# A change to a kernel

A Trainium2 kernel in Tile. Each change is traced through the code before it is run; then its result is given, and at the end why.

## The kernel

This version passes the check below.

~~~python
from contextlib import ExitStack
import concourse.bass as bass
import concourse.tile as tile
from concourse import mybir
from concourse.bass import ts
from concourse.masks import make_identity
from concourse._compat import with_exitstack
F32 = mybir.dt.float32
I32 = mybir.dt.int32
U32 = mybir.dt.uint32
AF = mybir.ActivationFunctionType
ALU = mybir.AluOpType
AX = mybir.AxisListType
PSUM = bass.MemoryType.PSUM
P = 128
ALPHA = 1.702
LIMIT = 7.0
EPS = 1e-5
TOP_K = 4
GELU_TOP = 6.9999529
SLOTS = 3
REASON = "the experts of blocks and slots are ordered by their numbers"
@with_exitstack
def kernel_body(
    ctx: ExitStack,
    tc: tile.TileContext,
    x: bass.AP,
    kv: bass.AP,
    g_xattn: bass.AP,
    g_ffn: bass.AP,
    norm_w: bass.AP,
    gate_w: bass.AP,
    gate_b: bass.AP,
    w1: bass.AP,
    b1: bass.AP,
    w2: bass.AP,
    b2: bass.AP,
    out: bass.AP,
):
    nc = tc.nc
    B, D, N = x.shape
    E, _, HC, _, I = w1.shape
    H = N
    IC = I // P
    DC = D // P
    NCH = N // P
    NT = B * DC
    T = NT * P
    K = TOP_K
    MAXB = T * K // P + E
    ROWS = E * NT + 2
    assert MAXB <= P
    out_rows = out.rearrange("b d n -> (b d) n")
    const = ctx.enter_context(tc.tile_pool(name="const", bufs=1))
    ring = ctx.enter_context(tc.tile_pool(name="ring", bufs=1))
    one = ctx.enter_context(tc.tile_pool(name="one", bufs=1))
    ps_h = ctx.enter_context(tc.tile_pool(name="ps_h", bufs=4, space=PSUM))
    ps_y = ctx.enter_context(tc.tile_pool(name="ps_y", bufs=2, space=PSUM))
    ps_t = ctx.enter_context(tc.tile_pool(name="ps_t", bufs=2, space=PSUM))
    t_rows = tc.dram_tile([T, H], F32, name="t_rows")
    table = tc.dram_tile([ROWS * P, 2], F32, name="table")
    others = tc.dram_tile([(E + 1) * P, 1], F32, name="others")
    bias_rows = tc.dram_tile([E, 3, I], F32, name="bias_rows")
    w1r = ring.tile([P, SLOTS, HC, 2, I], F32, name="w1r")
    w2r = ring.tile([P, SLOTS, IC, H], F32, name="w2r")
    br = ring.tile([P, SLOTS, 3, I], F32, name="br")
    assert H == I
    gx_raw = const.tile([P, 1], F32, name="gx_raw")
    gf_raw = const.tile([P, 1], F32, name="gf_raw")
    nc.scalar.dma_start(out=gx_raw, in_=g_xattn.partition_broadcast(P))
    nc.scalar.dma_start(out=gf_raw, in_=g_ffn.partition_broadcast(P))
    nw = const.tile([P, HC], F32, name="nw")
    nc.scalar.dma_start(out=nw, in_=norm_w)
    gw = const.tile([P, HC, E], F32, name="gw")
    nc.scalar.dma_start(out=gw, in_=gate_w)
    b1s = const.tile([P, E, 2, IC], F32, name="b1s")
    nc.scalar.dma_start(out=b1s, in_=b1)
    nc.scalar.dma_start(out=bias_rows[:, 2, :], in_=b2)
    gbc = const.tile([E, 1], F32, name="gbc")
    nc.scalar.dma_start(out=gbc, in_=gate_b.unsqueeze(1))
    ident = const.tile([P, P], F32, name="ident")
    make_identity(nc, ident)
    ones = const.tile([P, P], F32, name="ones")
    nc.gpsimd.memset(ones, 1.0)
    ahead = const.tile([P, P], F32, name="ahead")
    nc.gpsimd.affine_select(
        out=ahead,
        in_=ones,
        pattern=[[1, P]],
        compare_op=ALU.is_gt,
        fill=0.0,
        base=0,
        channel_multiplier=-1,
    )
    eps = const.tile([P, 1], F32, name="eps")
    nc.gpsimd.memset(eps, EPS)
    eps2 = const.tile([P, 1], F32, name="eps2")
    nc.gpsimd.memset(eps2, EPS * EPS)
    upto = const.tile([P, P], F32, name="upto")
    nc.gpsimd.iota(
        upto, [[1, P]], base=0, channel_multiplier=0,
        allow_small_or_imprecise_dtypes=True,
    )
    part = const.tile([P, 1], F32, name="part")
    nc.gpsimd.iota(
        part, [[0, 1]], base=0, channel_multiplier=1,
        allow_small_or_imprecise_dtypes=True,
    )
    tok = const.tile([P, NT], F32, name="tok")
    nc.gpsimd.iota(
        tok, [[P, NT]], base=0, channel_multiplier=1,
        allow_small_or_imprecise_dtypes=True,
    )
    steps = const.tile([P, NT - 1], F32, name="steps")
    nc.gpsimd.iota(
        steps, [[P, NT - 1]], base=P, channel_multiplier=0,
        allow_small_or_imprecise_dtypes=True,
    )
    laps = const.tile([P, E // SLOTS], F32, name="laps")
    nc.gpsimd.iota(
        laps, [[SLOTS, E // SLOTS]], base=SLOTS, channel_multiplier=0,
        allow_small_or_imprecise_dtypes=True,
    )
    ebase = const.tile([P, E], F32, name="ebase")
    nc.gpsimd.iota(
        ebase, [[T, E]], base=0, channel_multiplier=0,
        allow_small_or_imprecise_dtypes=True,
    )
    upper = const.tile([P, E, E], F32, name="upper")
    nc.gpsimd.memset(upper, 1.0)
    nc.gpsimd.affine_select(
        out=upper,
        in_=upper,
        pattern=[[1, E], [-1, E]],
        compare_op=ALU.is_ge,
        fill=0.0,
        base=0,
        channel_multiplier=0,
    )
    empty = const.tile([P, ROWS], F32, name="empty")
    nc.gpsimd.memset(empty, 0.0)
    for h in range(2):
        nc.gpsimd.dma_start(
            out=table.rearrange("(h p r) c -> h p (r c)", h=2, p=P)[h], in_=empty
        )
    nc.gpsimd.dma_start(
        out=others.rearrange("(e s) o -> e (s o)", s=P), in_=upto[0 : E + 1]
    )
    gx = const.tile([P, 1], F32, name="gx")
    nc.scalar.activation(gx, gx_raw, AF.Tanh)
    gf = const.tile([P, 1], F32, name="gf")
    nc.scalar.activation(gf, gf_raw, AF.Tanh)
    taken = [
        const.tile([P, DC, E], F32, name=f"taken{b}") for b in range(B + 1)
    ]
    nc.gpsimd.memset(taken[0], 0.0)
    nc.vector.tensor_scalar(
        b1s[:, :, 1, :], b1s[:, :, 1, :], 1.0, None, ALU.add
    )
    def load_hidden(e, slot, **kw):
        return nc.sync.dma_start(
            out=w1r[:, bass.ds(slot, 1)],
            in_=w1[bass.ds(e, 1)].rearrange("o p c s i -> p o c s i"),
            **kw,
        )
    def load_output(e, slot, **kw):
        return [
            nc.sync.dma_start(
                out=w2r[:, bass.ds(slot, 1)],
                in_=w2[bass.ds(e, 1)].rearrange("o p c h -> p o c h"),
                **kw,
            ),
            nc.sync.dma_start(
                out=br[:, bass.ds(slot, 1)].rearrange("p o s i -> p (o s i)"),
                in_=bias_rows[bass.ds(e, 1)]
                .rearrange("o s i -> (o s i)")
                .partition_broadcast(P),
                **kw,
            ),
        ]
    with tc.tile_pool(name="att", bufs=2) as ap:
        xs, kvs = {}, {}
        def load(b):
            xs[b] = ap.tile([P, DC, N], F32, tag="x", name=f"xs{b}", bufs=4)
            nc.sync.dma_start(
                out=xs[b], in_=x[b].rearrange("(c p) n -> p c n", p=P)
            )
            kvs[b] = ap.tile([P, DC, N], F32, tag="kv", name=f"kv{b}", bufs=3)
            nc.sync.dma_start(
                out=kvs[b], in_=kv[b].rearrange("(c p) n -> p c n", p=P)
            )
        load(0)
        load(1)
        pb1 = ps_t.tile([P, P], F32, tag="t", name="pb1")
        nc.tensor.transpose(pb1, b1s.rearrange("p e s c -> p (e s c)"), ident)
        b1t = ap.tile([P, P], F32, tag="b1t", name="b1t", bufs=1)
        nc.vector.tensor_copy(b1t, pb1)
        nc.sync.dma_start(
            out=bias_rows[:, 0:2, :].rearrange("e s (c i) -> e (s c) i", i=P),
            in_=b1t,
        )
        def stats(b, kind):
            mv = ap.tile([P, DC, 2], F32, tag=f"mv{kind}", name=f"mv{kind}_{b}", bufs=3)
            for c in range(DC):
                st = ap.tile([P, 6], F32, tag="st", name=f"st{kind}_{b}_{c}", bufs=3)
                nc.vector.bn_stats(st, xs[b][:, c, :])
                nc.vector.bn_aggr(mv[:, c, :], st)
            return mv
        def first_norm(b):
            mv = stats(b, 1)
            sd = ap.tile([P, DC], F32, tag="sd1", name=f"sd1_{b}")
            nc.scalar.activation(sd, mv[:, :, 1], AF.Sqrt, bias=eps)
            rs = ap.tile([P, DC], F32, tag="rs1", name=f"rs1_{b}")
            nc.vector.reciprocal(rs, sd)
            q = ap.tile([P, DC, N], F32, tag="q", name=f"q{b}")
            for c in range(DC):
                nc.vector.tensor_scalar(
                    q[:, c, :],
                    xs[b][:, c, :],
                    mv[:, c, 0:1],
                    rs[:, c : c + 1],
                    ALU.subtract,
                    ALU.mult,
                )
            return q
        def scores(b, q):
            kvT = ap.tile([P, NCH, D], F32, tag="kvT", name=f"kvT{b}")
            for n0 in range(0, NCH, 2):
                pt = ps_t.tile([P, 2, D], F32, tag="t", name=f"pkv{b}_{n0}")
                for k in range(2):
                    for c in range(DC):
                        nc.tensor.transpose(
                            pt[:, k, ts(c, P)], kvs[b][:, c, ts(n0 + k, P)], ident
                        )
                nc.scalar.copy(kvT[:, n0 : n0 + 2, :], pt)
            sc = ap.tile([P, NCH, N], F32, tag="sc", name=f"sc{b}")
            for n in range(NCH):
                ps = ps_h.tile([P, N], F32, tag="h", name=f"psc{b}_{n}")
                for c in range(DC):
                    nc.tensor.matmul(
                        ps,
                        q[:, c, ts(n, P)],
                        kvs[b][:, c, :],
                        start=(c == 0),
                        stop=(c == DC - 1),
                    )
                nc.scalar.activation(sc[:, n, :], ps, AF.Sigmoid, scale=D**-0.5)
            return kvT, sc
        def attend(b, kvT, sc):
            for c in range(DC):
                po = ps_y.tile([P, N], F32, tag="y", name=f"pav{b}_{c}")
                for n in range(NCH):
                    nc.tensor.matmul(
                        po,
                        kvT[:, n, ts(c, P)],
                        sc[:, n, :],
                        start=(n == 0),
                        stop=(n == NCH - 1),
                    )
                nc.vector.scalar_tensor_tensor(
                    xs[b][:, c, :], po, gx, xs[b][:, c, :], ALU.mult, ALU.add
                )
        us, lgs = {}, {}
        def second_norm(b):
            mv = stats(b, 2)
            sd = ap.tile([P, 2, DC], F32, tag="sd2", name=f"sd2_{b}")
            nc.scalar.activation(sd[:, 0, :], mv[:, :, 1], AF.Sqrt, bias=eps)
            nc.scalar.activation(
                sd[:, 1, :], mv[:, :, 1], AF.Sqrt, bias=eps2, scale=1.0 + EPS
            )
            rs = ap.tile([P, 2, DC], F32, tag="rs2", name=f"rs2_{b}")
            nc.vector.reciprocal(rs, sd)
            mr = ap.tile([P, 2, DC], F32, tag="mr", name=f"mr_{b}")
            nc.vector.scalar_tensor_tensor(
                mr,
                mv[:, :, 0].unsqueeze(1).to_broadcast([P, 2, DC]),
                -1.0,
                rs,
                ALU.mult,
                ALU.mult,
            )
            us[b] = ap.tile([P, DC, H], F32, tag="u", name=f"u{b}")
            for c in range(DC):
                nc.scalar.activation(
                    us[b][:, c, :],
                    xs[b][:, c, :],
                    AF.Identity,
                    bias=mr[:, 1, c : c + 1],
                    scale=rs[:, 1, c : c + 1],
                )
                nc.sync.dma_start(
                    out=t_rows[ts(b * DC + c, P), :], in_=us[b][:, c, :]
                )
            ss = ap.tile([P, 2, DC], F32, tag="ss", name=f"ss{b}")
            nc.vector.tensor_scalar(ss[:, 0, :], rs[:, 0, :], gf, 1.0, ALU.mult, ALU.add)
            nc.vector.tensor_scalar(ss[:, 1, :], mr[:, 0, :], gf, None, ALU.mult)
            for c in range(DC):
                nc.scalar.activation(
                    xs[b][:, c, :],
                    xs[b][:, c, :],
                    AF.Identity,
                    bias=ss[:, 1, c : c + 1],
                    scale=ss[:, 0, c : c + 1],
                )
                nc.scalar.dma_start(
                    out=out_rows[ts(b * DC + c, P), :], in_=xs[b][:, c, :]
                )
        def logits(b):
            tT = ap.tile([P, HC, D], F32, tag="tT", name=f"tT{b}", bufs=1)
            for c in range(DC):
                pt = ps_t.tile([P, HC, P], F32, tag="t", name=f"ptT{b}_{c}")
                for k in range(HC):
                    nc.tensor.transpose(pt[:, k, :], us[b][:, c, ts(k, P)], ident)
                nc.vector.tensor_tensor(
                    tT[:, :, ts(c, P)],
                    pt,
                    nw.unsqueeze(2).to_broadcast([P, HC, P]),
                    ALU.mult,
                )
            pl = ps_y.tile([E, D], F32, tag="y", name=f"pl{b}")
            for k in range(HC):
                nc.tensor.matmul(
                    pl, gw[:, k, :], tT[:, k, :], start=(k == 0), stop=(k == HC - 1)
                )
            lT = ap.tile([E, D], F32, tag="lT", name=f"lT{b}")
            nc.vector.tensor_scalar(lT, pl, gbc, None, ALU.add)
            plt = ps_t.tile([P, DC, E], F32, tag="t", name=f"plt{b}")
            for c in range(DC):
                nc.tensor.transpose(plt[:, c, :], lT[:, ts(c, P)], ident[0:E, 0:E])
            lgs[b] = ap.tile([P, DC, E], F32, tag="lg", name=f"lg{b}")
            nc.vector.tensor_copy(lgs[b], plt)
        def pass_over(mask, pe):
            at = ap.tile([P, DC, E], F32, tag="at", name="at", bufs=1)
            nc.vector.tensor_tensor(
                at, ebase.unsqueeze(1).to_broadcast([P, DC, E]), pe, ALU.subtract
            )
            nc.vector.tensor_tensor(
                at, at, tok[:, 0:DC].unsqueeze(2).to_broadcast([P, DC, E]), ALU.add
            )
            skip = ap.tile([P, DC, E], F32, tag="skip", name="skip", bufs=1)
            nc.vector.tensor_scalar(skip, at, P - 0.5, None, ALU.is_gt)
            nc.vector.tensor_tensor(skip, skip, mask, ALU.add)
            nc.vector.scalar_tensor_tensor(
                at, skip, float(2 * E * P), at, ALU.mult, ALU.add
            )
            nc.vector.scalar_tensor_tensor(
                at,
                ebase.unsqueeze(1).to_broadcast([P, DC, E]),
                float(P) / T,
                at,
                ALU.mult,
                ALU.add,
            )
            ati = ap.tile([P, DC * E], I32, tag="ati", name="ati", bufs=1)
            nc.vector.tensor_copy(ati, at.rearrange("p c e -> p (c e)"))
            return ati
        def lay(ati, which):
            for j in which:
                put = nc.gpsimd.indirect_dma_start(
                    out=others,
                    out_offset=bass.IndirectOffsetOnAxis(ap=ati[:, j : j + 1], axis=0),
                    in_=tok[:, j // E : j // E + 1],
                    in_offset=None,
                    bounds_check=E * P - 1,
                    oob_is_err=False,
                )
                for other in laid:
                    tc.declare_no_dep(
                        put.ins, other.ins, reason="each place is written once"
                    )
                laid.append(put)
        picks = {}
        def pick(b):
            lg = lgs.pop(b)
            top = ap.tile([P, DC, 8], F32, tag="top", name=f"top{b}")
            idx = ap.tile([P, DC, 8], U32, tag="idx", name=f"idx{b}")
            for c in range(DC):
                nc.vector.max(top[:, c, :], lg[:, c, :])
                nc.vector.max_index(idx[:, c, :], top[:, c, :], lg[:, c, :])
            idf = ap.tile([P, DC, K], F32, tag="idf", name=f"idf{b}")
            nc.vector.tensor_copy(idf, idx[:, :, 0:K])
            sel = ap.tile([P, DC, K, E], F32, tag="sel", name=f"sel{b}")
            nc.vector.tensor_tensor(
                sel,
                upto[:, 0:E].unsqueeze(1).unsqueeze(1).to_broadcast([P, DC, K, E]),
                idf.unsqueeze(3).to_broadcast([P, DC, K, E]),
                ALU.is_equal,
            )
            mask = ap.tile([P, DC, E], F32, tag="mask", name=f"mask{b}")
            nc.vector.tensor_reduce(
                mask, sel.rearrange("p c k e -> p c e k"), AX.X, ALU.add
            )
            nc.vector.tensor_tensor(
                taken[b][:, 1, :], taken[b][:, 0, :], mask[:, 0, :], ALU.add
            )
            nc.vector.tensor_tensor(
                taken[b + 1][:, 0, :], taken[b][:, 1, :], mask[:, 1, :], ALU.add
            )
            picks[b] = top, sel, mask
        def place(b):
            top, sel, mask = picks.pop(b)
            pp = ps_y.tile([P, DC, E], F32, tag="y", name=f"pp{b}")
            nc.tensor.matmul(pp, ahead, mask, start=True, stop=False)
            nc.tensor.matmul(pp, ones, taken[b], start=False, stop=True)
            pe = ap.tile([P, DC, E], F32, tag="pe", name=f"pe{b}")
            nc.vector.tensor_tensor(
                pe, pp, ebase.unsqueeze(1).to_broadcast([P, DC, E]), ALU.add
            )
            ws = ap.tile([P, DC, K, E], F32, tag="ws", name=f"ws{b}")
            nc.vector.tensor_tensor(
                ws, sel, pe.unsqueeze(2).to_broadcast([P, DC, K, E]), ALU.mult
            )
            slot = ap.tile([P, DC * K], F32, tag="slot", name=f"slot{b}")
            nc.vector.tensor_reduce(
                slot, ws.rearrange("p c k e -> p (c k) e"), AX.X, ALU.add
            )
            sloti = ap.tile([P, DC * K], I32, tag="sloti", name=f"sloti{b}", bufs=B)
            nc.vector.tensor_copy(sloti, slot)
            if b == 0:
                spots.append(pass_over(mask, pe))
            ex = ap.tile([P, DC, K], F32, tag="ex", name=f"ex{b}")
            nc.vector.tensor_tensor(
                ex,
                top[:, :, 0:K],
                top[:, :, 0:1].to_broadcast([P, DC, K]),
                ALU.subtract,
            )
            nc.scalar.activation(ex, ex, AF.Exp)
            sm = ap.tile([P, DC], F32, tag="sm", name=f"sm{b}")
            nc.vector.tensor_reduce(sm, ex, AX.X, ALU.add)
            nc.vector.reciprocal(sm, sm)
            pair = ap.tile([P, DC, K, 2], F32, tag="pair", name=f"pair{b}", bufs=B)
            nc.vector.scalar_tensor_tensor(
                pair[:, :, :, 1],
                ex,
                gf,
                sm.unsqueeze(2).to_broadcast([P, DC, K]),
                ALU.mult,
                ALU.mult,
            )
            nc.vector.tensor_copy(
                pair[:, :, :, 0],
                tok[:, ts(b, DC)].unsqueeze(2).to_broadcast([P, DC, K]),
            )
            for c in range(DC):
                for k in range(K):
                    j = c * K + k
                    put = nc.gpsimd.indirect_dma_start(
                        out=table,
                        out_offset=bass.IndirectOffsetOnAxis(
                            ap=sloti[:, j : j + 1], axis=0
                        ),
                        in_=pair[:, c, k, :],
                        in_offset=None,
                    )
                    for other in puts:
                        tc.declare_no_dep(
                            put.ins, other.ins, reason="each slot is written once"
                        )
                    puts.append(put)
            if 0 < b < B - 1:
                n = -(-DC * E // (B - 2))
                lay(spots[0], range((b - 1) * n, min(b * n, DC * E)))
        puts, laid, spots = [], [], []
        made, held = {}, {}
        made[0] = first_norm(0)
        for b in range(B):
            if b + 2 < B:
                load(b + 2)
            if b == 2:
                for e in range(SLOTS):
                    load_hidden(e, e)
                    load_output(e, e)
            held[b] = scores(b, made.pop(b))
            if b + 1 < B:
                made[b + 1] = first_norm(b + 1)
            if b > 2:
                place(b - 3)
            if b > 0:
                attend(b - 1, *held.pop(b - 1))
                second_norm(b - 1)
            if b > 1:
                logits(b - 2)
                pick(b - 2)
        place(B - 3)
        attend(B - 1, *held.pop(B - 1))
        second_norm(B - 1)
        logits(B - 2)
        pick(B - 2)
        place(B - 2)
        logits(B - 1)
        pick(B - 1)
        place(B - 1)
    moe = ctx.enter_context(tc.tile_pool(name="moe", bufs=2))
    def small(name, *shape, dtype=F32):
        return one.tile(list(shape), dtype, name=name)
    pcnt = ps_y.tile([P, E], F32, tag="y", name="pcnt")
    nc.tensor.matmul(pcnt, ones, taken[B][:, 0, :], start=True, stop=True)
    cnt = small("cnt", P, E)
    nc.vector.tensor_copy(cnt, pcnt)
    over = small("over", P, E, NT - 1)
    nc.vector.tensor_tensor(
        over,
        cnt.unsqueeze(2).to_broadcast([P, E, NT - 1]),
        steps.unsqueeze(1).to_broadcast([P, E, NT - 1]),
        ALU.is_gt,
    )
    nb = small("nb", P, E)
    nc.vector.tensor_reduce(nb, over, AX.X, ALU.add)
    nc.vector.tensor_scalar(nb, nb, 1.0, None, ALU.add)
    run = small("run", P, E, E)
    nc.vector.tensor_tensor(
        run, upper, nb.unsqueeze(1).to_broadcast([P, E, E]), ALU.mult
    )
    ends = small("ends", P, E)
    nc.vector.tensor_reduce(ends, run, AX.X, ALU.add)
    past = small("past", P, MAXB, E)
    nc.vector.tensor_tensor(
        past[0:1],
        ends[0:1].unsqueeze(1).to_broadcast([1, MAXB, E]),
        upto[0:1, 0:MAXB].unsqueeze(2).to_broadcast([1, MAXB, E]),
        ALU.is_le,
    )
    erow = small("erow", P, MAXB)
    nc.vector.tensor_reduce(erow[0:1], past[0:1], AX.X, ALU.add)
    nc.vector.tensor_scalar(erow[0:1], erow[0:1], float(E - 1), None, ALU.min)
    meta = small("meta", P, 4, MAXB, dtype=I32)
    rowf = small("rowf", P, 3, MAXB)
    turns = small("turns", P, MAXB)
    whole = small("whole", P, MAXB, E // SLOTS)
    nc.vector.tensor_tensor(
        whole[0:1],
        erow[0:1].unsqueeze(2).to_broadcast([1, MAXB, E // SLOTS]),
        laps[0:1].unsqueeze(1).to_broadcast([1, MAXB, E // SLOTS]),
        ALU.is_ge,
    )
    nc.vector.tensor_reduce(turns[0:1], whole[0:1], AX.X, ALU.add)
    nc.vector.scalar_tensor_tensor(
        turns[0:1], turns[0:1], -float(SLOTS), erow[0:1], ALU.mult, ALU.add
    )
    nc.vector.tensor_copy(meta[0:1, 0, :], turns[0:1])
    nc.vector.memset(meta[0:1, 1:4, 0:1], 0)
    nc.vector.tensor_tensor(
        rowf[0:1, 0, 1:MAXB], erow[0:1, 1:MAXB], erow[0:1, 0 : MAXB - 1], ALU.is_gt
    )
    nc.vector.scalar_tensor_tensor(
        rowf[0:1, 1, 1:MAXB],
        erow[0:1, 0 : MAXB - 1],
        float(E - SLOTS) - 0.5,
        rowf[0:1, 0, 1:MAXB],
        ALU.is_lt,
        ALU.mult,
    )
    nc.vector.tensor_scalar(
        rowf[0:1, 2, 1:MAXB],
        erow[0:1, 0 : MAXB - 1],
        float(SLOTS),
        float(E - 1),
        ALU.add,
        ALU.min,
    )
    nc.vector.tensor_copy(meta[0:1, 1:3, 1:MAXB], rowf[0:1, 1:3, 1:MAXB])
    nc.vector.tensor_copy(meta[0:1, 3, 1:MAXB], meta[0:1, 0, 0 : MAXB - 1])
    pb_ = small("pastp", P, E)
    nc.vector.tensor_scalar(pb_, ends, part, None, ALU.is_le)
    ecol = small("ecol", P, 1)
    nc.vector.tensor_reduce(ecol, pb_, AX.X, ALU.add)
    nc.vector.tensor_tensor(pb_, pb_, nb, ALU.mult)
    jcol = small("jcol", P, 1)
    nc.vector.tensor_reduce(jcol, pb_, AX.X, ALU.add)
    nc.vector.tensor_tensor(jcol, part, jcol, ALU.subtract)
    mine = small("mine", P, E)
    nc.vector.tensor_scalar(mine, upto[:, 0:E], ecol, None, ALU.is_equal)
    lim = small("lim", P, E)
    nc.vector.tensor_tensor(lim, mine, cnt, ALU.mult)
    limc = small("limc", P, 1)
    nc.vector.tensor_reduce(limc, lim, AX.X, ALU.add)
    nc.vector.scalar_tensor_tensor(limc, jcol, -float(P), limc, ALU.mult, ALU.add)
    rowc = small("rowc", P, 1)
    nc.vector.scalar_tensor_tensor(rowc, ecol, float(NT), jcol, ALU.mult, ALU.add)
    nc.vector.tensor_scalar(rowc, rowc, float(E * NT), None, ALU.min)
    rowi = small("rowi", P, 1, dtype=I32)
    nc.vector.tensor_copy(rowi, rowc)
    got = small("got", P, P, 2)
    nc.gpsimd.indirect_dma_start(
        out=got[0:MAXB].rearrange("p s c -> p (s c)"),
        out_offset=None,
        in_=table.rearrange("(r s) c -> r (s c)", s=P),
        in_offset=bass.IndirectOffsetOnAxis(ap=rowi[0:MAXB, :], axis=0),
    )
    ecoli = small("ecoli", P, 1, dtype=I32)
    nc.vector.tensor_copy(ecoli, ecol)
    pad = small("pad", P, P)
    nc.gpsimd.indirect_dma_start(
        out=pad[0:MAXB],
        out_offset=None,
        in_=others.rearrange("(e s) o -> e (s o)", s=P),
        in_offset=bass.IndirectOffsetOnAxis(ap=ecoli[0:MAXB, :], axis=0),
    )
    first = small("first", P, 1)
    nc.vector.tensor_scalar(first, jcol, 0.5, None, ALU.is_lt)
    nc.vector.tensor_tensor(pad[0:MAXB], pad[0:MAXB], upto[0:MAXB], ALU.subtract)
    nc.vector.scalar_tensor_tensor(
        pad[0:MAXB], pad[0:MAXB], first[0:MAXB], upto[0:MAXB], ALU.mult, ALU.add
    )
    full = small("full", P, P)
    nc.vector.tensor_scalar(full[0:MAXB], upto[0:MAXB], limc[0:MAXB], None, ALU.is_lt)
    ids = small("ids", P, P)
    nc.vector.tensor_tensor(ids[0:MAXB], got[0:MAXB, :, 0], pad[0:MAXB], ALU.subtract)
    nc.vector.tensor_tensor(ids[0:MAXB], ids[0:MAXB], full[0:MAXB], ALU.mult)
    nc.vector.tensor_tensor(ids[0:MAXB], ids[0:MAXB], pad[0:MAXB], ALU.add)
    gts = small("gts", P, P)
    nc.vector.tensor_tensor(gts[0:MAXB], got[0:MAXB, :, 1], full[0:MAXB], ALU.mult)
    pid = ps_t.tile([P, 2, P], F32, tag="t", name="pid")
    nc.tensor.transpose(pid[:, 0, 0:MAXB], ids[0:MAXB], ident[0:MAXB, 0:MAXB])
    nc.tensor.transpose(pid[:, 1, 0:MAXB], gts[0:MAXB], ident[0:MAXB, 0:MAXB])
    idsT = small("idsT", P, MAXB, dtype=I32)
    nc.vector.tensor_copy(idsT, pid[:, 0, 0:MAXB])
    gtsT = small("gtsT", P, MAXB)
    nc.vector.tensor_copy(gtsT, pid[:, 1, 0:MAXB])
    pe_at, dve_at, loads = {}, {}, {}
    def read(engine, r, b, top):
        return nc.values_load(
            meta[0:1, r, b : b + 1],
            engines=[engine],
            min_val=0,
            max_val=top,
            skip_runtime_bounds_check_because="the block table clamps its values",
        )
    ET = mybir.EngineType
    xgs, xTs, acts = {}, {}, {}
    def fetch(b):
        xg = moe.tile([P, H], F32, tag="xg", name=f"xg{b}", bufs=3)
        nc.gpsimd.indirect_dma_start(
            out=xg,
            out_offset=None,
            in_=t_rows,
            in_offset=bass.IndirectOffsetOnAxis(ap=idsT[:, b : b + 1], axis=0),
        )
        xgs[b] = xg
    def turn(b):
        px = ps_t.tile([P, HC, P], F32, tag="t", name=f"px{b}")
        xg = xgs.pop(b)
        for k in range(HC):
            nc.tensor.transpose(px[:, k, :], xg[:, ts(k, P)], ident)
        xT = moe.tile([P, HC, P], F32, tag="xT", name=f"xT{b}")
        nc.vector.tensor_tensor(
            xT, px, nw.unsqueeze(2).to_broadcast([P, HC, P]), ALU.mult
        )
        xTs[b] = xT
    last = {}
    def loaded(key, b, ins):
        for earlier in loads.get(key, {}).values():
            tc.declare_no_dep(ins.ins, earlier.ins, reason=REASON)
        loads.setdefault(key, {})[b] = ins
    def behind(key, b, ins):
        for step, load in loads.get(key, {}).items():
            if step != b - SLOTS + 1:
                tc.declare_no_dep(ins.ins, load.ins, reason=REASON)
        load = loads.get(key, {}).get(b - SLOTS + 1)
        if load is not None:
            tc.add_manual_dep(
                ins.ins,
                load.ins.name,
                mybir.DependencyInfo(
                    mybir.DependencyClass.Sync, mybir.DependencyReason.DATA
                ),
                reason=REASON,
            )
    def refill_hidden(b):
        go = read(ET.SP, 1, b, 1)
        e = read(ET.SP, 2, b, E - 1)
        s = read(ET.SP, 3, b, SLOTS - 1)
        loaded("w1", b, load_hidden(e, s, cond=go))
        last[b] = go, e, s
    def refill_output(b):
        go, e, s = last.pop(b)
        lw, lb = load_output(e, s, cond=go)
        loaded("w2", b, lw)
        loaded("b", b, lb)
    def hidden(b):
        s = read(ET.PE, 0, b, SLOTS - 1)
        halves = []
        xT = xTs.pop(b)
        for h in range(2):
            ph = ps_h.tile([P, I], F32, tag="h", name=f"ph{b}_{h}")
            for k in range(HC):
                m = nc.tensor.matmul(
                    ph,
                    xT[:, k, :],
                    w1r[:, bass.ds(s, 1), k, h, :].rearrange("p o i -> p (o i)"),
                    start=(k == 0),
                    stop=(k == HC - 1),
                )
                behind("w1", b, m)
            halves.append(ph)
            if h == 0 and b > 0:
                flip(b - 1)
        d = read(ET.DVE, 0, b, SLOTS - 1)
        bias = [
            br[:, bass.ds(d, 1), h, :].rearrange("p o i -> p (o i)") for h in range(3)
        ]
        ga = moe.tile([P, I], F32, tag="ga", name=f"ga{b}")
        behind("b", b, nc.vector.tensor_tensor(ga, halves[0], bias[0], ALU.add))
        gl = moe.tile([P, I], F32, tag="gl", name=f"gl{b}")
        nc.scalar.activation(gl, ga, AF.Gelu_apprx_sigmoid)
        v = moe.tile([P, I], F32, tag="v", name=f"v{b}")
        behind("b", b, nc.vector.tensor_tensor(v, halves[1], bias[1], ALU.add))
        nc.vector.tensor_scalar(v, v, 1.0 + LIMIT, 1.0 - LIMIT, ALU.min, ALU.max)
        act = moe.tile([P, I], F32, tag="act", name=f"act{b}")
        nc.vector.scalar_tensor_tensor(act, gl, GELU_TOP, v, ALU.min, ALU.mult)
        acts[b] = act, s, bias[2]
    def flip(b):
        act, s, bias = acts.pop(b)
        pa = ps_t.tile([P, IC, P], F32, tag="t", name=f"pa{b}")
        for k in range(IC):
            nc.tensor.transpose(pa[:, k, :], act[:, ts(k, P)], ident)
        aT = moe.tile([P, IC, P], F32, tag="aT", name=f"aT{b}")
        nc.scalar.copy(aT, pa)
        acts[b] = aT, s, bias
    def combine(b):
        aT, s, bias = acts.pop(b)
        py = ps_y.tile([P, H], F32, tag="y", name=f"py{b}")
        for k in range(IC):
            m = nc.tensor.matmul(
                py,
                aT[:, k, :],
                w2r[:, bass.ds(s, 1), k, :].rearrange("p o i -> p (o i)"),
                start=(k == 0),
                stop=(k == IC - 1),
            )
            behind("w2", b, m)
        yb = moe.tile([P, H], F32, tag="yb", name=f"yb{b}")
        behind("b", b, nc.vector.tensor_tensor(yb, py, bias, ALU.add))
        y = moe.tile([P, H], F32, tag="yo", name=f"yo{b}", bufs=3)
        nc.scalar.activation(y, yb, AF.Copy, scale=gtsT[:, b : b + 1])
        nc.gpsimd.indirect_dma_start(
            out=out_rows,
            out_offset=bass.IndirectOffsetOnAxis(ap=idsT[:, b : b + 1], axis=0),
            in_=y,
            in_offset=None,
            compute_op=ALU.add,
        )
    with tc.manual_schedule():
        fetch(0)
        fetch(1)
        turn(0)
        for b in range(MAXB):
            if b + 2 < MAXB:
                fetch(b + 2)
            if b > 0:
                refill_hidden(b)
            hidden(b)
            if b + 1 < MAXB:
                turn(b + 1)
            if b > 0:
                combine(b - 1)
                refill_output(b)
        flip(MAXB - 1)
        combine(MAXB - 1)
_INS = [
    "x",
    "ctx_2048",
    "g_xattn",
    "g_ffn",
    "L0_ffn_norm_w",
    "L0_ffn_gate_w",
    "L0_ffn_gate_b",
    "L0_ffn_w1",
    "L0_ffn_b1",
    "L0_ffn_w2",
    "L0_ffn_b2",
]
def _laid_out(name, a):
    if name == "L0_ffn_norm_w":
        return a.reshape(-1, P).T
    if name == "L0_ffn_gate_w":
        return a.reshape(a.shape[0], -1, P).transpose(2, 1, 0)
    if name == "L0_ffn_w1":
        e, o, h = a.shape
        return a.reshape(e, o // 2, 2, h // P, P).transpose(0, 4, 3, 2, 1)
    if name == "L0_ffn_b1":
        e, o = a.shape
        return a.reshape(e, o // 2 // P, P, 2).transpose(2, 0, 3, 1)
    if name == "L0_ffn_w2":
        e, d, i = a.shape
        return a.reshape(e, d, i // P, P).transpose(0, 3, 2, 1)
    return a
def kernel(**inputs):
    import numpy as _np
    import concourse.bacc as _bacc
    import concourse.tile as _tile
    from concourse import mybir as _mybir
    from concourse.bass_utils import run_bass_kernel_spmd as _run
    nc = _bacc.Bacc("TRN2", target_bir_lowering=False, num_devices=1)
    arrays, args = {}, []
    for name in _INS:
        a = _np.ascontiguousarray(_laid_out(name, _np.asarray(inputs[name])))
        arrays[f"in_{name}_dram"] = a
        args.append(
            nc.dram_tensor(
                f"in_{name}_dram", a.shape, _mybir.dt.from_np(a.dtype), kind="ExternalInput"
            ).ap()
        )
    shape = inputs["x"].shape
    o = nc.dram_tensor("out_0_dram", shape, F32, kind="ExternalOutput").ap()
    with _tile.TileContext(nc) as tc:
        kernel_body(tc, *args, o)
    r = _run(nc, [arrays], core_ids=[0])
    return r.results[0]["out_0_dram"]
~~~

## The check

Each version is built for the chip and then run in the instruction-level simulator with its race detector on. The run must end, and the outputs must be finite and agree with the reference within bounds. A version can fail by a data race, a semaphore race, a deadlock, NaN or inf, wrong values, a read of memory that it has not written, or a refusal by the build. The simulator fills memory that was never written with NaN and refuses most reads of bytes that still belong to an earlier tile. Tile gives a tile its slot at its first write; tiles of one tag take their slots in the order in which the code first writes them, while other ready work may be reordered; a deadlock over slots is found when the kernel is built.

## Change 1, to the kernel above

~~~diff
--- before.py
+++ after.py
@@ -561,6 +561,8 @@
     )
     nc.vector.tensor_copy(meta[0:1, 1:3, 1:MAXB], rowf[0:1, 1:3, 1:MAXB])
     nc.vector.tensor_copy(meta[0:1, 3, 1:MAXB], meta[0:1, 0, 0 : MAXB - 1])
+    toti = small("toti", P, 1, dtype=I32)
+    nc.vector.tensor_copy(toti[0:1], ends[0:1, E - 1 : E])
     pb_ = small("pastp", P, E)
     nc.vector.tensor_scalar(pb_, ends, part, None, ALU.is_le)
     ecol = small("ecol", P, 1)
@@ -678,7 +680,7 @@
         lw, lb = load_output(e, s, cond=go)
         loaded("w2", b, lw)
         loaded("b", b, lb)
-    def hidden(b):
+    def hidden(b, held):
         s = read(ET.PE, 0, b, SLOTS - 1)
         halves = []
         xT = xTs.pop(b)
@@ -694,7 +696,7 @@
                 )
                 behind("w1", b, m)
             halves.append(ph)
-            if h == 0 and b > 0:
+            if h == 0 and held:
                 flip(b - 1)
         d = read(ET.DVE, 0, b, SLOTS - 1)
         bias = [
@@ -742,22 +744,44 @@
             compute_op=ALU.add,
         )
     with tc.manual_schedule():
-        fetch(0)
-        fetch(1)
-        turn(0)
-        for b in range(MAXB):
-            if b + 2 < MAXB:
-                fetch(b + 2)
-            if b > 0:
-                refill_hidden(b)
-            hidden(b)
+        used = nc.values_load(
+            toti[0:1, 0:1],
+            min_val=E,
+            max_val=MAXB,
+            skip_runtime_bounds_check_because="the block table clamps its values",
+        )
+        def start(b):
+            fetch(b)
             if b + 1 < MAXB:
-                turn(b + 1)
-            if b > 0:
-                combine(b - 1)
-                refill_output(b)
-        flip(MAXB - 1)
-        combine(MAXB - 1)
+                fetch(b + 1)
+            turn(b)
+        def blocks(b0, b1, more):
+            for b in range(b0, b1):
+                if b + 2 < b1:
+                    fetch(b + 2)
+                if b > 0:
+                    refill_hidden(b)
+                hidden(b, b > b0)
+                if b + 1 < b1:
+                    turn(b + 1)
+                if b > b0:
+                    combine(b - 1)
+                if b > 0:
+                    refill_output(b)
+            if more:
+                start(b1)
+            flip(b1 - 1)
+            combine(b1 - 1)
+        def rest(b0):
+            if b0 == MAXB:
+                return
+            b1 = min(b0 + 4, MAXB)
+            with tc.If(used > b0):
+                blocks(b0, b1, b1 < MAXB)
+                rest(b1)
+        start(0)
+        blocks(0, 72, True)
+        rest(72)
 _INS = [
     "x",
     "ctx_2048",
~~~

### Trace

1. The diff, hunk by hunk.
- Hunk 1: new tile `toti` [P,1] I32 in pool `one`; partition 0 gets `ends[0:1, E-1:E]`.
- Hunks 2 and 3: `hidden(b, held)`; `flip(b-1)` now runs only when `held`. Touches tags `act`, `aT` and PSUM tag `t`.
- Hunk 4: `used` is loaded from `toti`. The loop becomes `start(0)`, `blocks(0,72,True)`, then nested `tc.If(used > b0)` groups of 4. Touches tags `xg` (bufs 3), `xT`, `act`, `aT` (bufs 2), `ps_t`, `ps_h`, `ps_y`, the rings `w1r`, `w2r`, `br`, and the manual edges in `behind`.

2. Sizes. The shapes are not printed. `pb1` is [P,P] from `b1s` as `(e s c)`, so E·2·IC = 128. `pt` [P,HC,P] fp32 fits one bank, so HC ≤ 4; IC = 4 gives E = 16. `pick` uses `mask[:,0]` and `mask[:,1]`, so DC = 2. MAXB = 4·NT + E = 8B + 16. B = 8 gives NT = 16, T = 2048 and MAXB = 80, the likeliest reading. Groups are then [72,76) and [76,80), and `rest(80)` returns.

3. `toti`. It is written by VectorE before `values_load` reads `toti[0:1,0:1]`, the same element. `ends[E-1]` is the sum of all `nb`, an exact small integer. Is it inside [E, MAXB]? Each `nb` ≥ 1, so it is at least 16. Each nb ≤ cnt/128 + 1, so the sum is at most 64 + 16 = 80. With 8192 picks over 16 experts, the sum of ceilings is typically near 72, so the first branch can go either way.

4. Are skipped blocks empty? For partition b ≥ used, every `ends` ≤ b, so `ecol` = E, `mine` = 0 and `limc` = −128·jcol ≤ 0. Then `full` = 0 and `gts` = 0. Such a block scatters y = 0 with add. Skipping it leaves `out` unchanged, and blocks b < used always run, because group b0 runs when used > b0.

5. Fetch and turn counts. `start(0)`: fetch 0, fetch 1, turn 0. In `blocks(0,72)`, b = 0 fetches 2, b = 69 fetches 71, and b = 70 and 71 fetch none. Turns run 1..71. `start(72)` fetches 72 and 73 and turns 72. In group [72,76), b = 72 fetches 74, b = 73 fetches 75, and turns run 73..75. `start(76)` fetches 76 and 77 and turns 76. The last group fetches 78 and 79, with `more` False. Every block is fetched and turned once, and every `pop` from the dictionaries finds its key.

6. Flip and combine. At b = b0 of a later group `held` is False and `combine(b-1)` is skipped. The previous group's tail already ran `flip(b1-1)` and `combine(b1-1)`. For b = 71: hidden(71) flips 70, then combine(70), refill_output(71), start(72), flip(71), combine(71). Each block is flipped and combined once.

7. Slots across the branch. At `If(used > 72)` the live tiles are xg73 and xT72; xg72 was freed by turn(72). Inside, xg74 and xg75 need two slots besides xg73, which is 3 of 3. xT73 is written after hidden(72), using 2 of 2. In the tail, xT72 is written after hidden(71) has read xT71, then pa71 follows px72 in tag `t`. No slot cycle follows from the printed lines. xg73 and xT72 are written outside the branch and last read inside it. When the branch is skipped they are never read, and nothing after the branch allocates those tags. The same holds for xg77 and xT76 one level down. How the builder releases a tile whose last reader is inside a branch is not printed.

8. Ring logic. `refill_*(b)` loads expert erow[b-1]+3 into the slot of erow[b-1] when the expert changes at b. Is refill_output(72) still after the last read of that slot? The readers are combine(71) on `w2r` and `br`, and hidden(71) on `br`. Both precede the branch in code, and refill_output(72) follows hidden(72) inside it. The write-after-read edge from a load to earlier readers is never removed: `loaded` drops only load-to-load edges, and `behind` drops only reader-to-load edges. The order is unchanged.

9. The read-after-write edges. A load at step b is first needed at block b+2, since every expert has at least one block. `behind` keeps only the edge to step b−2. In the old loop, for w1, block b's matmuls wait on load b−2, and earlier loads are covered by earlier matmuls on TensorE. The Trainium skill, "PSUM — Partial Sum Buffer", states that matmuls start and complete in program order. In the new code, hidden(72) and hidden(73) depend on loads 70 and 71, outside the branch. hidden(74) depends on load 72, inside. hidden(76) and hidden(77) depend on loads 74 and 75, in the enclosing branch body, which has certainly run. No reader depends on a load in a skipped block: every edge points to the same or an enclosing scope.

10. combine(71) moved after refill_output(71). In the old order combine(b) followed refill_output(b) as well (combine(b−1) ran in trip b, after refill_output(b−1)). `loads["w2"]` holds steps up to 71. The edge to 69 is kept, and 70 and 71 are dropped. Load 71, when `go` = 1, writes the slot of erow[70], which differs from the slot of erow[71] = erow[70]+1. Load 70 writes the slot of erow[69], with erow[70] = erow[69]+1 and erow[71] at most erow[69]+2, so it is another slot mod 3. These accesses are disjoint.

11. Do skipped refills starve a live block? A load in a skipped block b ≥ used would serve blocks ≥ b+2, all skipped. `go` is also 0 once erow[b-1] ≥ 13. No live block loses weights.

12. Registers. The tail's `s` and `bias[2]` in `acts` are read in hidden(b1−1) and used in combine(b1−1). For group [72,76) both lie in the same body, before the nested `If`. `last[b]` is set and popped in one trip. No register value crosses out of a branch; `used` only crosses inward, and it is loaded without an `engines` restriction.

13. Scatters. The accumulating scatters to `out_rows` carry no dropped edge, so Tile orders them. The Trainium skill, "DMA: Bandwidth & Descriptors", requires each to wait for the earlier one's semaphore; the change removes no such wait. The indices in `idsT` are untouched.

14. Weighing. The counts close, skipped blocks add only zeros, and all ring edges point to code that has run. The riskiest new access is hidden(72) reading `w1r` inside the branch after load 70 outside it. It is closed by the `add_manual_dep` in `behind` with step `b - SLOTS + 1`. What remains is unprinted builder behaviour: manual edges across a branch, tiles living across a branch, and `If` under `manual_schedule`. None of these is a fault shown by the printed lines. The version is expected to pass.

Verdict before the run: it passes the check (chance of passing: 66 in 100).

### Result

The version deadlocked.

~~~text
DeadlockException: Deadlock detected!
Tile xg78_6811 (needed by I-6810, BassTileConditionalBlock from kernel.py::779) is waiting for a slot of tag 'xg' of pool 'moe' (bufs=3); only 2 of that tag's slots are held (by xg73_6511, xg77_6780), but this control-flow block can't start until as many are free as its body uses.
If the tiles on a line above must be live at the same time, raise bufs= for their tag or give some of them another tag.
  line 831, in kernel: with _tile.TileContext(nc) as tc:
~~~

## Trying a fix

The message names xg78, the block I-6810 and tag `xg` with bufs=3. Taking MAXB as 80 (likely), I-6810 is the inner `If(used > 76)`. Its body fetches 78 and 79, so it needs two slots besides the one that xg77 holds. `start(76)` left xg77 unread, and xg73, fetched before the outer `If` and read by `turn(73)` inside it, is still held, likely until the outer block ends. One slot is free. The line that set this off is `start(b1)` under `if more`: it carries tiles into a branch. Tag `xT` has the same slip: xT72 and xT76 would fill its two slots before xT77. The repair tried here lets no `xg` or `xT` tile cross a branch. Moving `start` inside cures both tags at any depth; larger `bufs` would have to grow with the nesting.

~~~diff
--- before.py
+++ after.py
@@ -756,5 +756,6 @@
                 fetch(b + 1)
             turn(b)
-        def blocks(b0, b1, more):
+        def blocks(b0, b1):
+            start(b0)
             for b in range(b0, b1):
                 if b + 2 < b1:
@@ -769,6 +770,4 @@
                 if b > 0:
                     refill_output(b)
-            if more:
-                start(b1)
             flip(b1 - 1)
             combine(b1 - 1)
@@ -778,8 +777,7 @@
             b1 = min(b0 + 4, MAXB)
             with tc.If(used > b0):
-                blocks(b0, b1, b1 < MAXB)
+                blocks(b0, b1)
                 rest(b1)
-        start(0)
-        blocks(0, 72, True)
+        blocks(0, 72)
         rest(72)
 _INS = [
~~~

Each group now fetches, turns, flips and combines only its own blocks, so no `xg` or `xT` tile should be held when an `If` begins. Each block is still fetched and turned once, and the patch adds no SBUF space. The remaining risk is a second fault that the deadlock hid: the edges that `behind` adds from `hidden(72)` to a load outside the branch, or a register value. That keeps the chance well below certain. Chance of passing: 77 in 100.

The patched version passed the check.

The pass confirms that carrying tiles into a branch was the fault: with `start(b0)` inside each group, the build finds an order. It cures the deadlock for the check, not shown on a chip. It gives up the prefetch of the next group's blocks ahead of `flip(b1 - 1)` and `combine(b1 - 1)`. The `xT` clash was counted but not tested alone, and the release time of xg73 stays a guess, marked likely.

## Why change 1 failed

The rule comes from the message, as it puts it: this control-flow block can't start until as many slots of tag `xg` are free as its body uses, here the two for xg78 and xg79. A tile written outside an open branch and read inside it can still count against that number. The kernel before the change used the same `bufs=3` but no branch, so each `xg` slot came free after its `turn` and no block had to claim several at once.

On a chip. The build stops while the instructions are being ordered, so no program exists and nothing reaches a chip.

The trace in hindsight. Step 7 went wrong in "No slot cycle follows from the printed lines." It counted slots at the first branch only, and in effect assumed, without checking, that xg73 has freed its slot before the nested branch starts. It noted that the release rule was not printed, then took the favourable reading. The printed `rest(b1)`, indented under `with tc.If(used > b0)`, shows that the outer branch is still open there. Counting carried tiles as held until their branch ends gives a demand of 4 against 3. Step 14 listed "tiles living across a branch" as a residual doubt and still forecast a pass. The counts of steps 5 and 6 hold on recount. The pass of the patched version showed no second fault behind the deadlock.

To carry over. When a change writes pool tiles before a `tc.If` that reads them, count each tag's slots at the entry of that block and of every block nested in it. Treat as held the tiles written before the block and read inside it, and those carried into a branch that is still open, and compare the free slots with the slots that the block's body uses besides those its own tiles already hold.
